# A change to a kernel

A Trainium2 kernel in raw Bass. Each change is traced through the code before it is run; then its result is given, and at the end why.

## The inputs

From the reference program:

~~~python
kernel_name = 'mk_xattn_ffn_d1_seqx_r8_e0f634'
~~~

The reference program's inputs, by name, type and shape:

~~~text
x: float32 [128, 64, 128]
ctx_1024: float32 [128, 64, 128]
mask_BxS2_bf0: bool [128, 64]
L0_xattn_Wq: float32 [128, 1024]
L0_xattn_Wk: float32 [128, 1024]
L0_xattn_Wv: float32 [128, 1024]
L0_xattn_Wo: float32 [1024, 128]
L0_xattn_bo: float32 [128]
L0_ffn_w_gate: float32 [512, 128]
L0_ffn_w_up: float32 [512, 128]
L0_ffn_w_down: float32 [128, 512]
~~~

## The kernel

This version passes the check below. Parts that the changes do not touch are left out, as marked.

~~~python
import math
from contextlib import ExitStack
import numpy as np
import concourse.bass as bass
from concourse import mybir
F32 = mybir.dt.float32
F32R = mybir.dt.float32r
BF16 = mybir.dt.bfloat16
U8 = mybir.dt.uint8
ALU = mybir.AluOpType
ACT = mybir.ActivationFunctionType
AX = mybir.AxisListType.X
AXY = mybir.AxisListType.XY
P = 128
FLT_MAX = float(np.finfo(np.float32).max)
ROUND = 1.5 * 2.0**23
EPS_LN = 1e-5
EPS_Q = 1e-5
QMAX = 127.0
def build(nc, v_mem, x, x_t, ctx_t, mask, wq, wk, wv, wo, bo, ffn_w, ident, causal, out):
    GROUPS, D, GP = x.shape[0], x.shape[3], x.shape[2]
    HP = wq.shape[1]
    H = 2 * HP
    DH = 64
    F = ffn_w.shape[2]
    FB = F // P
    TILES = GROUPS * GP
    QB, S = 4, 64
    R = P // QB
    QUADS = TILES // 2
    LAST = QUADS - 1
    BANK = 512
    SCALE = DH ** -0.5
    assert D == P and 2 * S == P and 2 * R == S and H == 16 and GP == 4 and GROUPS % 2 == 0 and F == BANK
    with ExitStack() as es:
        sb = lambda name, shape, dt=F32: es.enter_context(nc.sbuf_tensor(name, shape, dt))
        sem = lambda name: es.enter_context(nc.semaphore(name))
        ps = lambda name, n: es.enter_context(nc.psum_tensor(name, [P, n * BANK], F32))
# ... lines 39 to 44 left out
        ps_u = ps("ps_u", 1)
        banks = [ps_up[:, 0:BANK], ps_up[:, BANK:], ps_low[:, :], ps_kv[:, :],
                 ps_a[:, :], ps_b[:, :], ps_g[:, :], ps_u[:, :]]
# ... lines 48 to 56 left out
        wg_t = sb("wg_t", [P, F], BF16)
        wu_t = sb("wu_t", [P, F], BF16)
        wd_t = sb("wd_t", [P, FB, D], BF16)
        ws = sb("ws", [P, 3])
        ws_rec = sb("ws_rec", [P, 3])
        ws_half = sb("ws_half", [P, 1])
        neg_half = sb("neg_half", [P, 2])
# ... lines 64 to 87 left out
        xn2 = sb("xn2", [P, 2, D])
        xq = sb("xq", [P, 2, D])
        xq_t = sb("xq_t", [P, 2, P], BF16)
        amax2, clip2, qs2 = (sb(n, [P, 2]) for n in ("amax2", "clip2", "qs2"))
        g_half, h_scale, o_scale, qs3 = ([sb(f"{n}{i}", [P, 2]) for i in range(2)]
                                         for n in ("g_half", "h_scale", "o_scale", "qs3"))
        gated = sb("gated", [P, 2, F])
        gated_end = sb("gated_end", [P, 2, F])
        hid_t_end = sb("hid_t_end", [P, 2, FB, P], BF16)
        hid = sb("hid", [P, 2, F])
        hid_b = sb("hid_b", [P, 2, F], BF16)
        hid_t = sb("hid_t", [P, 2, FB, P], BF16)
        amax3, clip3, rec3 = (sb(n, [P, 2]) for n in ("amax3", "clip3", "rec3"))
        end_buf = kp[0][:, :, :].rearrange("p a b -> p (a b)")
        prob_up = [prob_up[:, :, :, :], end_buf[:, 0:1024].rearrange("p (c h j) -> p c h j", c=2, j=R)]
        prob_low = [prob_low[:, :, :], end_buf[:, 1024:1536].rearrange("p (h j) -> p h j", j=R)]
        prob_t = [prob_t[:, :, :], end_buf[:, 1536:3072].rearrange("p (a i) -> p a i", i=P)]
        vp = [vp[:, :, :, :, :], end_buf[:, 3072:7168].rearrange("p (b c a e) -> p b c a e", b=QB, c=2, e=D)]
        hid = [hid[:, :, :], end_buf[:, 7168:8192].rearrange("p (c f) -> p c f", f=F)]
        gated = [[gated[:, c, :] for c in range(2)], [gated_end[:, c, :] for c in range(2)]]
        hid_t = [hid_t[:, :, :, :], hid_t_end[:, :, :, :]]
        last = lambda n: n // LAST
        scratch = kp[1][:, :, :].rearrange("p a b -> p (a b)")
        cut = lambda i, n=1024: scratch[:, i * 1024:i * 1024 + n]
        mask_u8 = cut(0, 512).bitcast(U8)
# ... lines 113 to 124 left out
        const_set, absum_done, mean_ready, mean_done, tern_step = (sem(n) for n in (
            "const_set", "absum_done", "mean_ready", "mean_done", "tern_step"))
        m_ready, m_hi_done, m_lo_done, n_ready, n_hi_done, n_lo_done = (sem(n) for n in (
            "m_ready", "m_hi_done", "m_lo_done", "n_ready", "n_hi_done", "n_lo_done"))
        nsum_ready, nsum_done = sem("nsum_ready"), sem("nsum_done")
        bias_done, unseen_step = sem("bias_done"), sem("unseen_step")
        k_ready, scores_ready = sem("k_ready"), sem("scores_ready")
        wq_sum, wq_centred = sem("wq_sum"), sem("wq_centred")
        pt_ready, attn_ready, xqt_ready, gate_ready, up_ready, ht_moved, down_ready = (sem(n) for n in (
            "pt_ready", "attn_ready", "xqt_ready", "gate_ready", "up_ready", "ht_moved", "down_ready"))
        late_ready = sem("late_ready")
        ht_ready, ht_evac = sem("ht_ready"), sem("ht_evac")
        rows_ready, rows_evac = sem("rows_ready"), sem("rows_evac")
        rows_saved = [sem(f"rows_saved{i}") for i in range(2 * QB)]
        vp_loaded, vp_end = sem("vp_loaded"), sem("vp_end")
        cthi_ready, k_evac, pt_evac, xqt_evac, exp_done, tanh_done = (sem(n) for n in (
            "cthi_ready", "k_evac", "pt_evac", "xqt_evac", "exp_done", "tanh_done"))
        hq_ready = sem("hq_ready")
        ctlo_ready, biased, max_done, sum_step, ln1_step = (sem(n) for n in (
            "ctlo_ready", "biased", "max_done", "sum_step", "ln1_step"))
        x1_done, ln2_step, xq_ready, h_step, x2_done = (sem(n) for n in (
            "x1_done", "ln2_step", "xq_ready", "h_step", "x2_done"))
        latesum_done, late_added = sem("latesum_done"), sem("late_added")
        shifted, normed, rstd1_done, rstd2_done, xres_ready, hb_ready, laterep_done = (sem(n) for n in (
            "shifted", "normed", "rstd1_done", "rstd2_done", "xres_ready", "hb_ready", "laterep_done"))
        HEAD_ORDER = [8 * half + 2 * k + par for half in range(2) for par in range(2) for k in range(4)]
        SUM_STEPS, LN1_STEPS, LN2_STEPS, H_STEPS = 4, 5, 12, 10
        V_UNITS = K_UNITS = 8
        K_BANK, N_BANK = (4, 5, 6, 7), (0, 1, 2, 3)
        GATE_BANK = {(LAST - 2, 0): (7, 0), (LAST - 2, 1): (1, 2), (LAST - 1, 0): (7, 0), (LAST - 1, 1): (1, 2),
                     (LAST, 0): (6, 5), (LAST, 1): (7, 0)}
        gate_bank = lambda n, c: GATE_BANK.get((n, c), (6, 7))
        END_BANK = (3, 6, 7, 0, 1, 2, 3, 6)
# ... lines 158 to 163 left out
        FILL = "o0 o1 o2 o3 k0 k1 o4 k2 o5 k3 o6 k4 o7 k5 k6 k7"
        FIRST_FILL = [("v", 0, u) for u in range(V_UNITS)]
        def fills(n):
            own = FIRST_FILL if n == 0 else []
            if makes_k(n):
                return own + [("kv"[c == "o"], n + (c == "o"), int(u)) for c, u in (w for w in FILL.split())]
            return own + [("v", n + 1, u) for u in range(V_UNITS) if live(n + 1)]
        def evacuated(n, i):
            kind, m, u = fills(n)[i]
            return (k_evac, H + K_UNITS * m + u + 1) if kind == "k" else (rows_evac, V_UNITS * m + u + 1)
        PERIODS = range(QUADS - 2)
        block = es.enter_context(nc.Block())
        @block.sync
        def _(sp):
# ... lines 178 to 196 left out
            def load_xt(g):
                sp.wait_ge(scores_ready, 4 * (g - 1))
                sp.dma_start(xt[g % 2][:], x_t[g]).then_inc(xt_loaded[g % 2], 16)
            def load_ctx(g):
                sp.wait_ge(latesum_done, g - 1)
                sp.wait_ge(ctlo_ready, g - 1)
                sp.dma_start(ct[g % 2][:], ctx_t[g]).then_inc(ctx_loaded[g % 2], 16)
            def store(n):
                g, cols = n // 2, slice(2 * (n % 2), 2 * (n % 2) + 2)
                sp.wait_ge(x2_done, 2 * n + 2)
                sp.dma_start(out[g][:, cols, :], x1[g % 2][:, cols, :]).then_inc(stored[g % 2], 16)
            def turn_hid(n):
                for c in range(2):
                    sp.wait_ge(hb_ready, 2 * n + c + 1)
                    if n:
                        sp.wait_ge(down_ready, n)
                    sp.dma_start_transpose(hid_t[0][:, c, :, :], hid_b[:, c, :]).then_inc(ht_moved, 16)
            def save_row(n, u):
                jh, h4 = u // QB, u % QB
                if n >= 2:
                    sp.wait_ge(vp_loaded, 16 * (n - 1))
                sp.wait_ge(rows_evac, V_UNITS * n + u + 1)
                sp.dma_start(v_mem[n % 2, h4 * R:(h4 + 1) * R, :, jh, :], v_rows[u][:, :, :].rearrange("p a e -> p (a e)")).then_inc(rows_saved[u], 16)
            def load_v(n):
                if n and n < LAST:
                    sp.wait_ge(attn_ready, n)
                for u in range(V_UNITS):
                    sp.wait_ge(rows_saved[u], 16 * (n + 1))
                sp.dma_start(vp[last(n)].rearrange("p b c a e -> p (b c a e)"),
                             v_mem[n % 2].rearrange("p b c x -> p (b c x)")).then_inc(vp_loaded, 16)
            for n in PERIODS:
                g, r = n // 2, n % 2
# ... lines 229 to 248 left out
                if live(n + 1):
                    for u in range(4, V_UNITS):
                        save_row(n + 1, u)
            turn_hid(LAST - 3)
            load_v(LAST - 1)
            for jh in range(2):
                for u in range(QB * jh, QB * jh + QB):
                    save_row(LAST, u)
            for jh in range(2):
                for u in range(QB * jh, QB * jh + QB):
                    sp.wait_ge(rows_saved[u], 16 * (LAST + 1))
                sp.dma_start(vp[1][:, :, jh, :, :].rearrange("p b a e -> p b (a e)"),
                             v_mem[LAST % 2, :, :, jh, :]).then_inc(vp_end, 16)
            store(LAST - 3)
            turn_hid(LAST - 2)
            store(LAST - 2)
            turn_hid(LAST - 1)
            store(LAST - 1)
            store(LAST)
            for i in range(2):
                sp.wait_ge(stored[i], 16 * 2 * (GROUPS // 2))
        @block.tensor
        def _(pe):
            mm = nc.tensor.matmul
            def warm_up(count):
                for _ in range(count):
                    mm(ps_u[:, :], zeros[:, 0:P], zeros, start=True, stop=True)
            def make_m(half):
                pe.wait_ge(wqk_in[half], 32)
                pe.wait_ge(wq_centred, half + 1)
                for k in range(4):
                    for par in range(2):
                        r = slice(DH * par, DH * par + DH)
                        t = mm(banks[2 * half + par][:, k * P:(k + 1) * P], w_t[0][r, 4 * half + k, :],
                               w_t[1][r, 4 * half + k, :], start=True, stop=True)
                        if k == 3:
                            t.then_inc(m_ready, 1)
            pe.wait_ge(const_set, 1)
            warm_up(3)
            make_m(0)
            warm_up(1)
            def k_unit(h, par, dst):
                hi, lo = m_hi[:, h % 2, h // 2, :], m_lo[:, h % 2, h // 2, :]
                mm(dst, hi, ct_hi[par][:], start=True, stop=False)
                mm(dst, hi, ct_lo[par][:], start=False, stop=False)
                mm(dst, lo, ct_hi[par][:], start=False, stop=True).then_inc(k_ready, 1)
            def heads_of(w, h4):
                return w[:, h4 % 2, QB * (h4 // 2):QB * (h4 // 2) + QB, :].rearrange("p a e -> p (a e)")
            def v_unit(n, u, dst):
                par, col = n // 2 % 2, (2 * (n % 2) + u // QB) * P
                cols = slice(col, col + P)
                hi, lo = heads_of(n_hi, u % QB), heads_of(n_lo, u % QB)
                mm(dst, ct_hi[par][:, cols], hi, start=True, stop=False)
                mm(dst, ct_lo[par][:, cols], hi, start=False, stop=False)
                mm(dst, ct_hi[par][:, cols], lo, start=False, stop=True).then_inc(rows_ready, 1)
            def make_n(half):
                pe.wait_ge(wvo_in, 32)
                for k in range(4):
                    for par in range(2):
                        r, a = slice(DH * par, DH * par + DH), 2 * k + half
                        t = mm(banks[N_BANK[2 * half + par]][:, k * P:(k + 1) * P], w_t[2][r, a, :], wo_sb[r, a, :],
                               start=True, stop=True)
                        if k == 3:
                            t.then_inc(n_ready, 1)
# ... lines 313 to 327 left out
            def sum_n():
                for a in range(HP):
                    t = mm(ps_a[:, 0:D], w_t[2][:, a, :], wo_sb[:, a, :], start=(a == 0), stop=(a == HP - 1))
                t.then_inc(nsum_ready, 1)
            def mean_weights():
                pe.wait_ge(absum_done, 3)
                pe.wait_ge(const_set, 4)
                mm(ps_g[:, 0:3], ones_sb, f_sum, start=True, stop=True).then_inc(mean_ready, 1)
            def fill(n, i):
# ... lines 337 to 354 left out
                else:
                    v_unit(m, u, banks[fill_bank(n, i)])
            def fill_end(n, u):
                if u >= 6:
                    pe.wait_ge(rows_evac, V_UNITS * n + u - 5)
                elif u >= 3:
                    pe.wait_ge(biased, 3 * n + 2 + u // 5)
                elif u:
                    pe.wait_ge(h_step, H_STEPS * (n - 3) + 4)
                else:
                    pe.wait_ge(*evacuated(n - 2, len(fills(n - 2)) - 1))
                v_unit(n, u, banks[END_BANK[u]])
            def scores(n):
                g, r0, par = n // 2, n % 2, n // 2 % 2
                if r0 == 0:
                    pe.wait_ge(k_evac, H * g + H // 2)
                    pe.wait_ge(xt_loaded[par], 16 * (g // 2 + 1))
                if n == 0:
                    pe.wait_ge(n_lo_done, 2)
                elif n == LAST:
                    pe.wait_ge(biased, 3 * n - 1)
                else:
                    pe.wait_ge(*evacuated(n - 1, len(fills(n - 1)) - 3))
                part = 2 - r0
                w = H // part
                for c in range(part):
                    if c:
                        pe.wait_ge(k_evac, H * g + H)
                    for half in range(2):
                        for r in range(QB):
                            rows = slice(2 * r0 * P + r * R, 2 * r0 * P + r * R + R)
                            key = (2 * r0 + half) * P + r * R
                            col = half * BANK + c * w * R
                            t = mm(ps_up[r * R:(r + 1) * R, col:col + w * R], xt[par][:, rows],
                                   kp[par][:, c * w:(c + 1) * w, key:key + R], start=True, stop=True)
                t.then_inc(scores_ready, 1)
                if n == 0:
                    pe.wait_ge(n_lo_done, 3)
                elif n == LAST:
                    pe.wait_ge(biased, 3 * n)
                elif n:
                    pe.wait_ge(*evacuated(n - 1, len(fills(n - 1)) - 2))
                for r in range(QB):
                    rows = slice((2 * r0 + 1) * P + r * R, (2 * r0 + 1) * P + r * R + R)
                    key = 2 * r0 * P + r * R
                    t = mm(ps_low[r * R:(r + 1) * R, :], xt[par][:, rows],
                           kp[par][:, :, key:key + R], start=True, stop=True)
                t.then_inc(scores_ready, 1)
            def attend(n):
                pe.wait_ge(pt_evac, 3 * n + 3)
                if n == LAST:
                    pe.wait_ge(vp_end, 32)
                else:
                    pe.wait_ge(vp_loaded, 16 * (n + 1))
                if n and n < LAST:
                    pe.wait_ge(x1_done, n)
                    pe.wait_ge(xqt_evac, n)
                dst, pt, w = out_bank(n), prob_t[last(n)], vp[last(n)]
                for a in range(HP):
                    for r in range(QB):
                        t = mm(dst[r * R:(r + 1) * R, 0:D], pt[:, a, r * R:(r + 1) * R], w[:, r, a // QB, a % QB, :],
                               start=(a == 0), stop=(a == HP - 1))
                for a in range(QB):
                    for r in range(QB):
                        t = mm(dst[r * R:(r + 1) * R, D:2 * D], pt[:, HP + a, r * R:(r + 1) * R], w[:, r, 0, a, :],
                               start=(a == 0), stop=(a == QB - 1))
                t.then_inc(attn_ready, 1)
            def turn_hid(n, c):
                pe.wait_ge(hq_ready, 2 * n + c + 1)
                for k in range(FB):
                    t = nc.tensor.transpose(banks[1 + c][:, k * P:(k + 1) * P], hid[1][:, c, k * P:(k + 1) * P], id_sb[:])
                t.then_inc(ht_ready, 1)
            def keep_clock(n, step, count):
                pe.wait_ge(h_step, H_STEPS * n + step)
                for _ in range(count):
                    mm(banks[3], xq_t[:, 0, :], wg_t[:], start=True, stop=True)
            def down(n):
                if n == LAST:
                    pe.wait_ge(ht_evac, 2)
                else:
                    pe.wait_ge(ht_moved, 32 * n + 32)
                if n == LAST - 2:
                    pe.wait_ge(x1_done, n + 2)
                    pe.wait_ge(xqt_evac, n + 2)
                elif n > LAST - 2:
                    pe.wait_ge(x2_done, 2 * n)
                for c in range(2):
                    for k in range(FB):
                        t = mm(down_bank(n)[:, c * D:(c + 1) * D], hid_t[last(n)][:, c, k, :], wd_t[:, k, :], start=(k == 0), stop=(k == FB - 1))
                t.then_inc(down_ready, 1)
            def late(n):
                if n == 0:
                    pe.wait_ge(nsum_done, 1)
                pe.wait_ge(laterep_done, n // 2 + 1)
                col = (2 + last(n)) * D
                mm(ps_b[:, col:col + D], late_rep[:, n % 2 * QB:n % 2 * QB + QB, :].rearrange("p b i -> p (b i)"), n_sum[:],
                   start=True, stop=True).then_inc(late_ready, 1)
            def transpose_xq(n):
                for c in range(2):
                    pe.wait_ge(xq_ready, 2 * n + c + 1)
                    t = nc.tensor.transpose(out_bank(n)[:, (2 + c) * D:(3 + c) * D], xq[:, c, :], id_sb[:])
                t.then_inc(xqt_ready, 1)
            def gate_up(n, c):
                g_bank, u_bank = gate_bank(n, c)
                if c == 0:
                    pe.wait_ge(xqt_evac, n + 1)
                    if n == 0:
                        pe.wait_ge(tern_step, 9)
                if n == LAST:
                    pe.wait_ge(*((pt_evac, 3 * n + 3), (h_step, H_STEPS * (n - 1) + 2))[c])
                elif n == LAST - 1 and c == 0:
                    pe.wait_ge(h_step, H_STEPS * (n - 1) + 4)
                elif n == LAST - 2:
                    pe.wait_ge(rows_evac, V_UNITS * LAST + 4 + 2 * c)
                elif c == 0 and n:
                    pe.wait_ge(h_step, H_STEPS * (n - 1) + 4)
                elif c == 1 and n < LAST - 2:
                    pe.wait_ge(h_step, H_STEPS * n + 1)
                mm(banks[g_bank], xq_t[:, c, :], wg_t[:], start=True, stop=True).then_inc(gate_ready, 1)
                if c == 1 and n < LAST - 2:
                    pe.wait_ge(h_step, H_STEPS * n + 2)
                mm(banks[u_bank], xq_t[:, c, :], wu_t[:], start=True, stop=True).then_inc(up_ready, 1)
            def prob_transposes(n, part):
                src = (prob_low if part == 2 else prob_up)[last(n)]
                flat = (src if part == 2 else src[:, part, :, :]).rearrange("p h j -> p (h j)")
                pe.wait_ge(normed, 3 * n + part + 1)
                if n == LAST:
                    pe.wait_ge(pt_evac, 3 * n - 2 + part)
                elif part == 0:
                    pe.wait_ge(late_added, n + 1 + n // (LAST - 1))
                    if live(n, 2):
                        pe.wait_ge(x2_done, 2 * (n - 2) + 2)
                elif n == LAST - 1:
                    pe.wait_ge(rows_evac, V_UNITS * LAST + 6 + part)
                elif part == 1:
                    pe.wait_ge(nsum_done, 1)
                    if n:
                        pe.wait_ge(xqt_evac, n)
                        pe.wait_ge(x1_done, n)
                else:
                    pe.wait_ge(pt_evac, 3 * n + 1)
                for k in range(4):
                    t = nc.tensor.transpose(banks[pt_bank(n, part)][:, k * P:(k + 1) * P], flat[:, k * P:(k + 1) * P], id_sb[:])
                t.then_inc(pt_ready, 1)
# ... lines 499 to 524 left out
                    prob_transposes(n, 0)
                if live(n):
                    prob_transposes(n, 1)
                if live(n, 1):
                    gate_up(n - 1, 1)
                for i in range(12, 16):
                    fill(n, i)
                if live(n):
                    prob_transposes(n, 2)
            A, B = LAST - 1, LAST
            scores(A)
            attend(A - 1)
            scores(B)
            fill_end(B, 0)
            fill_end(B, 1)
            fill_end(B, 2)
            fill_end(B, 3)
            fill_end(B, 4)
            fill_end(B, 5)
            late(A)
            late(B)
            down(A - 2)
            transpose_xq(A - 1)
            fill_end(B, 6)
            fill_end(B, 7)
            gate_up(A - 1, 0)
            gate_up(A - 1, 1)
            prob_transposes(A, 0)
            prob_transposes(A, 1)
            prob_transposes(A, 2)
            attend(A)
            prob_transposes(B, 0)
            prob_transposes(B, 1)
            prob_transposes(B, 2)
            attend(B)
            transpose_xq(A)
            gate_up(A, 0)
            gate_up(A, 1)
            down(A - 1)
            transpose_xq(B)
            gate_up(B, 0)
            gate_up(B, 1)
            keep_clock(A, 5, 4)
            keep_clock(B, 2, 6)
            keep_clock(B, 4, 5)
            keep_clock(B, 5, 3)
            down(A)
            turn_hid(B, 0)
            turn_hid(B, 1)
            down(B)
        @block.scalar
        def _(act):
            copy = lambda dst, src, **kw: nc.scalar.activation(dst, src, ACT.Copy, **kw)
            flat = lambda t: t.rearrange("p a d -> p (a d)")
            def round_ctx(g):
                act.wait_ge(ctx_loaded[g % 2], 16 * (g // 2 + 1))
                copy(ct_hi[g % 2][:], ct[g % 2][:]).then_inc(cthi_ready, 1)
            round_ctx(0)
            def take_m(k):
                act.wait_ge(m_ready, k + 1)
                copy(flat(m_hi[:, k % 2, 4 * (k // 2):4 * (k // 2) + 4, :]), banks[k], scale=SCALE).then_inc(m_hi_done, 1)
            take_m(0)
            take_m(1)
            def take_k(par, h, n, bank):
                act.wait_ge(k_ready, n)
                copy(kp[par][:, h, :].rearrange("p (c b j) -> p c b j", b=QB, j=R),
                     banks[bank].rearrange("p (c j b) -> p c b j", b=QB, j=R)).then_inc(k_evac, 1)
            def take_n(k):
                act.wait_ge(n_ready, k + 1)
                copy(flat(n_hi[:, k % 2, 4 * (k // 2):4 * (k // 2) + 4, :]), banks[N_BANK[k]]).then_inc(n_hi_done, 1)
            for n, h in enumerate(HEAD_ORDER):
                take_k(0, h, n + 1, K_BANK[n % 4])
# ... lines 597 to 604 left out
            round_ctx(1)
            def exponential(n, c):
                act.wait_ge(shifted, 2 * n + c + 1)
                t = (prob_up, prob_low)[c][last(n)]
                nc.scalar.activation(t, t, ACT.Exp).then_inc(exp_done, 1)
            def take_n_sum():
                act.wait_ge(nsum_ready, 1)
                copy(n_sum[:], ps_a[:, 0:D], scale=1.0 / (S * R)).then_inc(nsum_done, 1)
            def take_row(n, u, bank):
                act.wait_ge(rows_ready, V_UNITS * n + u + 1)
                if n:
                    act.wait_ge(rows_saved[u], 16 * n)
                copy(flat(v_rows[u][:, :, :]), banks[bank]).then_inc(rows_evac, 1)
            def take(n, i):
                i += len(FIRST_FILL) if n == 0 else 0
                if i >= len(fills(n)):
                    return
                kind, m, u = fills(n)[i]
                if kind == "k":
                    take_k((m // 2 + 1) % 2, 8 * (m % 2) + u, H + K_UNITS * m + u + 1, i % 4)
                else:
                    take_row(m, u, fill_bank(n, i))
            def round_hid(n, c):
                act.wait_ge(h_step, H_STEPS * n + 9)
                copy(hid[last(n)][:, c, :], hid[last(n)][:, c, :], scale=qs3[last(n)][:, c:c + 1], bias=ROUND).then_inc(hq_ready, 1)
            def take_xq(n):
                act.wait_ge(xqt_ready, n + 1)
                copy(xq_t[:, :, :].rearrange("p c i -> p (c i)"), out_bank(n)[:, 2 * D:4 * D],
                     bias=-ROUND).then_inc(xqt_evac, 1)
            def take_hid(c):
                act.wait_ge(ht_ready, c + 1)
                copy(flat(hid_t[1][:, c, :, :]), banks[1 + c], bias=-ROUND).then_inc(ht_evac, 1)
            def tanh(n, c):
                act.wait_ge(gate_ready, 2 * n + c + 1)
                act.wait_ge(ln2_step, LN2_STEPS * n + 11)
                nc.scalar.activation(gated[last(n)][c], banks[gate_bank(n, c)[0]], ACT.Tanh, scale=g_half[last(n)][:, c:c + 1]).then_inc(tanh_done, 1)
            def take_probs(n, part):
                act.wait_ge(pt_ready, 3 * n + part + 1)
                copy(flat(prob_t[last(n)][:, 4 * part:4 * part + 4, :]), banks[pt_bank(n, part)]).then_inc(pt_evac, 1)
            for n in PERIODS:
                if live(n, 2):
                    round_hid(n - 2, 0)
                    round_hid(n - 2, 1)
                if n == 0:
                    for i in range(-V_UNITS, -2):
                        take(0, i)
                    exponential(0, 0)
                    take(0, -2)
# ... lines 653 to 676 left out
                if live(n, 1):
                    tanh(n - 1, 1)
                take(n, 12)
                if live(n) and n % 2 == 1 and n // 2 + 2 < GROUPS:
                    round_ctx(n // 2 + 2)
                for i in range(13, 16):
                    take(n, i)
                if live(n):
                    take_probs(n, 2)
            A, B = LAST - 1, LAST
            round_hid(A - 2, 0)
            round_hid(A - 2, 1)
            exponential(A, 0)
            exponential(A, 1)
            take_row(B, 0, END_BANK[0])
            take_row(B, 1, END_BANK[1])
            take_row(B, 2, END_BANK[2])
            take_row(B, 3, END_BANK[3])
            exponential(B, 0)
            take_row(B, 4, END_BANK[4])
            exponential(B, 1)
            take_row(B, 5, END_BANK[5])
            take_xq(A - 1)
            take_row(B, 6, END_BANK[6])
            take_row(B, 7, END_BANK[7])
            tanh(A - 1, 0)
            tanh(A - 1, 1)
            take_probs(A, 0)
            take_probs(A, 1)
            take_probs(A, 2)
            round_hid(A - 1, 0)
            round_hid(A - 1, 1)
            take_probs(B, 0)
            take_probs(B, 1)
            take_probs(B, 2)
            take_xq(A)
            tanh(A, 0)
            tanh(A, 1)
            take_xq(B)
            tanh(B, 0)
            tanh(B, 1)
            round_hid(A, 0)
# ... lines 719 to 724 left out
        def _(dve):
            v = nc.vector
            v.memset(zeros, 0.0).then_inc(const_set, 1)
            v.memset(ones_sb, 1.0).then_inc(const_set, 1)
            v.memset(neg_half[:], -0.5).then_inc(const_set, 1)
            v.memset(neg_round[:], -ROUND).then_inc(const_set, 1)
            flat = lambda t: t.rearrange("p a d -> p (a d)")
            n_part = QUADS // 4
            def make_bias(k):
                quads = slice(k * n_part, (k + 1) * n_part)
                masked = mask_u8[:, k * n_part * S:(k + 1) * n_part * S].rearrange("p (n j) -> p n j", j=S)
                v.scalar_tensor_tensor(bias_up[:, quads, :], masked, -FLT_MAX,
                                       causal_sb[:, 0:S].rearrange("p (o j) -> p o j", o=1).broadcast_to([P, n_part, S]),
                                       ALU.mult, ALU.min).then_inc(bias_done, 1)
                v.scalar_tensor_tensor(bias_low[:, quads, :], masked[:, :, 0:R], -FLT_MAX,
                                       causal_sb[:, S:].rearrange("p (o j) -> p o j", o=1).broadcast_to([P, n_part, R]),
                                       ALU.mult, ALU.min).then_inc(bias_done, 1)
            def centre_wq(half):
                dve.wait_ge(wqk_in[half], 32)
                w = w_t[1][:, 4 * half:4 * half + 4, :]
                v.tensor_reduce(wq_mean[:, 4 * half:4 * half + 4], w, AX, ALU.add).then_inc(wq_sum, 1)
                dve.wait_ge(wq_sum, half + 1)
                v.scalar_tensor_tensor(w, wq_mean[:, 4 * half:4 * half + 4].rearrange("p (a o) -> p a o", o=1).broadcast_to([P, 4, D]),
                                       -1.0 / D, w, ALU.mult, ALU.add).then_inc(wq_centred, 1)
            def ln1_stats(m):
                g = m // 2
                dve.wait_ge(xres_loaded[g % 2], 16 * (g // 2 + 1))
                for c in range(2):
                    v.bn_stats(st1[:, c, :], x_res[g % 2][:, 2 * (m % 2) + c, :]).then_inc(ln1_step, 1)
                for c in range(2):
                    dve.wait_ge(ln1_step, LN1_STEPS * m + c + 1)
                    v.bn_aggr(mv1[:, c, :], st1[:, c, :]).then_inc(ln1_step, 1)
                dve.wait_ge(ln1_step, LN1_STEPS * m + 4)
                v.tensor_scalar(ve1[:], mv1[:, :, 1], EPS_LN, None, ALU.add).then_inc(ln1_step, 1)
            def sum_ctx(g):
                dve.wait_ge(ctx_loaded[g % 2], 16 * (g // 2 + 1))
                v.tensor_reduce(late_sum[g % 2][:].rearrange("p (r b) -> p r b", b=QB),
                                ct[g % 2][:].rearrange("p (r c j b) -> p r c b j", c=2, b=QB, j=R)[:, :, 1, :, :], AX,
                                ALU.add).then_inc(latesum_done, 1)
            def low_part(dst, src, hi, factor, done):
                v.scalar_tensor_tensor(flat(dst), src, factor, flat(hi).bitcast(F32),
                                       ALU.mult, ALU.subtract).then_inc(done, 1)
            def m_low(k):
                dve.wait_ge(m_hi_done, k + 1)
                half = slice(4 * (k // 2), 4 * (k // 2) + 4)
                low_part(m_lo[:, k % 2, half, :], banks[k], m_hi[:, k % 2, half, :], SCALE, m_lo_done)
            def n_low(k):
                dve.wait_ge(n_hi_done, k + 1)
                half = slice(4 * (k // 2), 4 * (k // 2) + 4)
                low_part(n_lo[:, k % 2, half, :], banks[N_BANK[k]], n_hi[:, k % 2, half, :], 1.0, n_lo_done)
# ... lines 775 to 796 left out
            def sum_weights():
                dve.wait_ge(ffn_in, 48)
                for w in range(3):
                    v.tensor_reduce(f_sum[:, w:w + 1], tern[w], AX, ALU.add, apply_absolute_value=True).then_inc(absum_done, 1)
            def make_ternary():
# ... lines 802 to 807 left out
                for w, dst in enumerate((wg_t[:, :], wu_t[:, :], flat(wd_t[:, :, :]))):
                    v.tensor_scalar(tern[w], tern[w], ws_rec[:, w:w + 1], ROUND, ALU.mult, ALU.add).then_inc(tern_step, 1)
                    dve.wait_ge(tern_step, 3 * w + 1)
                    v.tensor_scalar(tern[w], tern[w], ROUND, 1.0, ALU.subtract, ALU.min).then_inc(tern_step, 1)
                    dve.wait_ge(tern_step, 3 * w + 2)
                    v.tensor_scalar(dst, tern[w], -1.0, None, ALU.max).then_inc(tern_step, 1)
            by_head = [t.rearrange("p c h j -> p h c j") for t in prob_up]
            def shift_scores(n):
                dve.wait_ge(rstd1_done, n + 1)
                dve.wait_ge(scores_ready, 2 * n + 1)
                for c in range(2):
                    v.scalar_tensor_tensor(prob_up[last(n)][:, c, :, :], banks[c].rearrange("p (h j) -> p h j", j=R), rs1[:, 0:1],
                                           bias_up[:, n:n + 1, c * R:(c + 1) * R].broadcast_to([P, H, R]),
                                           ALU.mult, ALU.add).then_inc(biased, 1)
                dve.wait_ge(scores_ready, 2 * n + 2)
                v.scalar_tensor_tensor(prob_low[last(n)], ps_low[:, :].rearrange("p (h j) -> p h j", j=R), rs1[:, 1:2],
                                       bias_low[:, n:n + 1, :].broadcast_to([P, H, R]), ALU.mult, ALU.add).then_inc(biased, 1)
                dve.wait_ge(biased, 3 * n + 2)
                v.tensor_reduce(row_max[last(n)][:, 0, :], by_head[last(n)], AXY, ALU.max).then_inc(max_done, 1)
                dve.wait_ge(biased, 3 * n + 3)
                v.tensor_reduce(row_max[last(n)][:, 1, :], prob_low[last(n)], AX, ALU.max).then_inc(max_done, 1)
            def sum_rows(n, c):
                dve.wait_ge(exp_done, 2 * n + c + 1)
                if c == 0:
                    v.tensor_reduce(row_sum[last(n)][:, 0, :], by_head[last(n)], AXY, ALU.add).then_inc(sum_step, 1)
                else:
                    v.tensor_reduce(row_sum[last(n)][:, 1, :], prob_low[last(n)], AX, ALU.add).then_inc(sum_step, 1)
            def invert_sums(n):
                dve.wait_ge(sum_step, SUM_STEPS * n + 2)
                v.tensor_scalar(row_sum[last(n)][:, 1, :], row_sum[last(n)][:, 1, :], unseen[:, n:n + 1], None, ALU.add).then_inc(sum_step, 1)
                dve.wait_ge(sum_step, SUM_STEPS * n + 3)
                v.reciprocal(row_rec[last(n)][:, :, :], row_sum[last(n)][:, :, :]).then_inc(sum_step, 1)
            def first_residual(n):
                g, cols = n // 2, slice(2 * (n % 2), 2 * (n % 2) + 2)
                x1_n = x1[g % 2][:, cols, :]
                if g >= 2:
                    dve.wait_ge(stored[g % 2], 16 * 2 * (g // 2))
                dve.wait_ge(attn_ready, n + 1)
                dve.wait_ge(late_added, n + 1)
                v.tensor_tensor(x1_n, out_bank(n)[:, 0:2 * D].rearrange("p (c d) -> p c d", d=D), x_res[g % 2][:, cols, :],
                                ALU.add).then_inc(x1_done, 1)
                dve.wait_ge(x1_done, n + 1)
                for c in range(2):
                    v.bn_stats(st2[:, c, :], x1_n[:, c, :]).then_inc(ln2_step, 1)
                for c in range(2):
                    dve.wait_ge(ln2_step, LN2_STEPS * n + c + 1)
                    v.bn_aggr(mv2[:, c, :], st2[:, c, :]).then_inc(ln2_step, 1)
                dve.wait_ge(ln2_step, LN2_STEPS * n + 4)
                v.tensor_scalar(ve2[:], mv2[:, :, 1], EPS_LN, None, ALU.add).then_inc(ln2_step, 1)
            def quantise_x(n):
                g, f = n // 2, LN2_STEPS * n
                x1_n = x1[g % 2][:, 2 * (n % 2):2 * (n % 2) + 2, :]
                dve.wait_ge(rstd2_done, n + 1)
                for c in range(2):
                    v.tensor_scalar(xn2[:, c, :], x1_n[:, c, :], mv2[:, c, 0:1], rs2[:, c:c + 1],
                                    ALU.subtract, ALU.mult).then_inc(ln2_step, 1)
                dve.wait_ge(ln2_step, f + 7)
                v.tensor_reduce(amax2[:], xn2[:], AX, ALU.max, apply_absolute_value=True).then_inc(ln2_step, 1)
                dve.wait_ge(ln2_step, f + 8)
                v.tensor_scalar(clip2[:], amax2[:], EPS_Q, 1.0 / QMAX, ALU.max, ALU.mult).then_inc(ln2_step, 1)
                dve.wait_ge(ln2_step, f + 9)
                v.reciprocal(qs2[:], clip2[:]).then_inc(ln2_step, 1)
                v.tensor_scalar(g_half[last(n)][:], clip2[:], ws_half[:], None, ALU.mult).then_inc(ln2_step, 1)
                dve.wait_ge(ln2_step, f + 10)
                if n:
                    dve.wait_ge(xqt_ready, n)
                for c in range(2):
                    v.tensor_scalar(xq[:, c, :], xn2[:, c, :], qs2[:, c:c + 1], ROUND,
                                    ALU.mult, ALU.add).then_inc(xq_ready, 1)
                dve.wait_ge(ln2_step, f + 11)
                v.scalar_tensor_tensor(h_scale[last(n)][:], g_half[last(n)][:], ws[:, 1:2], clip2[:], ALU.mult, ALU.mult).then_inc(ln2_step, 1)
            def gate_hid(n, c):
                f = H_STEPS * n + 2 * c
                g_bank, u_bank = gate_bank(n, c)
                gat = gated[last(n)][c]
                dve.wait_ge(tanh_done, 2 * n + c + 1)
                v.scalar_tensor_tensor(gat, gat, 1.0, banks[g_bank], ALU.add, ALU.mult).then_inc(h_step, 1)
                dve.wait_ge(h_step, f + 1)
                dve.wait_ge(up_ready, 2 * n + c + 1)
                if n and n < LAST:
                    dve.wait_ge(hb_ready, 2 * (n - 1) + c + 1)
                v.tensor_tensor(hid[last(n)][:, c, :], gat, banks[u_bank], ALU.mult).then_inc(h_step, 1)
            def scale_hid(n):
                f = H_STEPS * n
                dve.wait_ge(h_step, f + 4)
                v.tensor_reduce(amax3[:], hid[last(n)], AX, ALU.max, apply_absolute_value=True).then_inc(h_step, 1)
                dve.wait_ge(h_step, f + 5)
                dve.wait_ge(ln2_step, LN2_STEPS * n + 12)
                v.tensor_tensor(clip3[:], amax3[:], h_scale[last(n)][:], ALU.mult).then_inc(h_step, 1)
                dve.wait_ge(h_step, f + 6)
                v.tensor_scalar(clip3[:], clip3[:], EPS_Q, None, ALU.max).then_inc(h_step, 1)
                dve.wait_ge(h_step, f + 7)
                v.reciprocal(rec3[:], clip3[:]).then_inc(h_step, 1)
                dve.wait_ge(h_step, f + 8)
                v.scalar_tensor_tensor(qs3[last(n)][:], rec3[:], QMAX, h_scale[last(n)][:], ALU.mult, ALU.mult).then_inc(h_step, 1)
                v.tensor_scalar(o_scale[last(n)][:], clip3[:], ws[:, 2:3], 1.0 / QMAX, ALU.mult, ALU.mult).then_inc(h_step, 1)
            def second_residual(n):
                dve.wait_ge(down_ready, n + 1)
                dve.wait_ge(h_step, H_STEPS * n + 10)
                for c in range(2):
                    o = x1[n // 2 % 2][:, 2 * (n % 2) + c, :]
                    v.scalar_tensor_tensor(o, down_bank(n)[:, c * D:(c + 1) * D], o_scale[last(n)][:, c:c + 1], o,
                                           ALU.mult, ALU.add).then_inc(x2_done, 1)
            def add_late(n):
                g = n // 2
                o = x_res[g % 2][:, 2 * (n % 2) + 1, :]
                dve.wait_ge(late_ready, n + 1)
                dve.wait_ge(xres_ready, n + 1)
                col = (2 + last(n)) * D
                v.scalar_tensor_tensor(o, ps_b[:, col:col + D], unseen[:, n:n + 1], o, ALU.mult, ALU.add).then_inc(late_added, 1)
            for n in PERIODS:
                if live(n):
# ... lines 920 to 939 left out
                    gate_hid(n - 1, 0)
                if live(n, 1):
                    gate_hid(n - 1, 1)
                    scale_hid(n - 1)
                if n == 0:
                    make_ternary()
            A, B = LAST - 1, LAST
            shift_scores(A)
            ln1_stats(B)
            first_residual(A - 1)
            shift_scores(B)
            sum_rows(A, 0)
            quantise_x(A - 1)
            sum_rows(A, 1)
            second_residual(A - 2)
            add_late(A)
            invert_sums(A)
            add_late(B)
            sum_rows(B, 0)
            sum_rows(B, 1)
            invert_sums(B)
            gate_hid(A - 1, 0)
            gate_hid(A - 1, 1)
            scale_hid(A - 1)
            first_residual(A)
            quantise_x(A)
            first_residual(B)
            quantise_x(B)
            gate_hid(A, 0)
            gate_hid(A, 1)
            second_residual(A - 1)
# ... lines 971 to 977 left out
        def _(pool):
            p = nc.gpsimd
            def rstd(dst, src, done):
                p.tensor_tensor(dst[:], src[:], neg_half[:], ALU.pow).then_inc(done, 1)
            def residual(n):
                g, cols = n // 2, slice(2 * (n % 2), 2 * (n % 2) + 2)
                pool.wait_ge(rstd1_done, n + 1)
                p.tensor_tensor(x_res[g % 2][:, cols, :], x_res[g % 2][:, cols, :],
                                bo_sb[:].rearrange("p (o d) -> p o d", o=1).broadcast_to([P, 2, D]),
                                ALU.add).then_inc(xres_ready, 1)
            def spread_late(g):
                pool.wait_ge(latesum_done, g + 1)
                if g:
                    pool.wait_ge(late_ready, 2 * g)
                p.tensor_copy(late_rep[:], late_sum[g % 2][:].rearrange("p (b o) -> p b o", o=1)
                              .broadcast_to([P, 2 * QB, R])).then_inc(laterep_done, 1)
            def rstd1(m):
                pool.wait_ge(ln1_step, LN1_STEPS * m + 5)
                rstd(rs1, ve1, rstd1_done)
            def rows(t, heads, keys):
                return t.rearrange("p (h o) -> p h o", o=1).broadcast_to([P, heads, keys])
            pool.wait_ge(const_set, 4)
            rstd1(0)
            spread_late(0)
            pool.wait_ge(bo_in, 16)
            residual(0)
            def split_ctx(g):
                pool.wait_ge(cthi_ready, g + 1)
                p.tensor_tensor(ct_lo[g % 2][:], ct[g % 2][:], ct_hi[g % 2][:].bitcast(F32), ALU.subtract).then_inc(ctlo_ready, 1)
            def lift_hid(n):
                for c in range(2):
                    pool.wait_ge(hq_ready, 2 * n + c + 1)
                    if n:
                        pool.wait_ge(ht_moved, 32 * n)
                    p.tensor_tensor(hid_b[:, c, :], hid[0][:, c, :], neg_round[:].broadcast_to([P, F]), ALU.add).then_inc(hb_ready, 1)
            def lower_upper(n):
                up, top = prob_up[last(n)], row_max[last(n)]
                pool.wait_ge(max_done, 2 * n + 1)
                p.tensor_tensor(up, up, top[:, 0, :].rearrange("p (c h o) -> p c h o", c=1, o=1)
                                .broadcast_to([P, 2, H, R]), ALU.subtract).then_inc(shifted, 1)
            def lower_lower(n):
                low, top = prob_low[last(n)], row_max[last(n)]
                pool.wait_ge(max_done, 2 * n + 2)
                p.tensor_tensor(low, low, rows(top[:, 1, :], H, R), ALU.subtract).then_inc(shifted, 1)
            def normalise(n):
                up, low, rec = prob_up[last(n)], prob_low[last(n)], row_rec[last(n)]
                pool.wait_ge(sum_step, SUM_STEPS * n + 4)
                for half in range(2):
                    p.tensor_tensor(up[:, half, :, :], up[:, half, :, :],
                                    rows(rec[:, 0, :], H, R), ALU.mult).then_inc(normed, 1)
                p.tensor_tensor(low, low, rows(rec[:, 1, :], H, R), ALU.mult).then_inc(normed, 1)
            def rstd2(n):
                pool.wait_ge(ln2_step, LN2_STEPS * n + 5)
                rstd(rs2, ve2, rstd2_done)
# ... lines 1032 to 1050 left out
            A, B = LAST - 1, LAST
# ... lines 1052 to 1065 left out
def kernel(**inputs):
# ... lines 1067 to 1070 left out
    B, S, D = x.shape
    R, QB = S // 2, 2 * P // S
# ... lines 1073 to 1092 left out
    args = [nc.dram_tensor(name, a.shape, mybir.dt.from_np(a.dtype), kind="ExternalInput").ap() for name, a in arrays.items()]
    out = nc.dram_tensor("out", arrays["in_x"].shape, F32, kind="ExternalOutput").ap()
    v_mem = nc.dram_tensor("v_mem", [2, P, QB, 2, QB * D], F32, kind="Internal").ap()
# ... lines 1096 to 1100 left out
~~~

## The check

Each version is built for the chip and then run in the instruction-level simulator with its race detector on. The run must end, and the outputs must be finite and agree with the reference within bounds. A version can fail by a data race, a semaphore race, a deadlock, NaN or inf, wrong values, a read of memory that it has not written, or a refusal by the build. The simulator fills memory that was never written with NaN and refuses most reads of bytes that still belong to an earlier tile.

## Change 1, to the kernel above

~~~diff
--- before.py
+++ after.py
@@ -97,6 +97,7 @@
         hid = sb("hid", [P, 2, F])
         hid_b = sb("hid_b", [P, 2, F], BF16)
         hid_t = sb("hid_t", [P, 2, FB, P], BF16)
+        silu_in = sb("silu_in", [P, 1])
         amax3, clip3, rec3 = (sb(n, [P, 2]) for n in ("amax3", "clip3", "rec3"))
         end_buf = kp[0][:, :, :].rearrange("p a b -> p (a b)")
         prob_up = [prob_up[:, :, :, :], end_buf[:, 0:1024].rearrange("p (c h j) -> p c h j", c=2, j=R)]
@@ -136,7 +137,7 @@
         ht_ready, ht_evac = sem("ht_ready"), sem("ht_evac")
         rows_ready, rows_evac = sem("rows_ready"), sem("rows_evac")
         rows_saved = [sem(f"rows_saved{i}") for i in range(2 * QB)]
-        vp_loaded, vp_end = sem("vp_loaded"), sem("vp_end")
+        vp_loaded = sem("vp_loaded")
         cthi_ready, k_evac, pt_evac, xqt_evac, exp_done, tanh_done = (sem(n) for n in (
             "cthi_ready", "k_evac", "pt_evac", "xqt_evac", "exp_done", "tanh_done"))
         hq_ready = sem("hq_ready")
@@ -258,7 +259,7 @@
                 for u in range(QB * jh, QB * jh + QB):
                     sp.wait_ge(rows_saved[u], 16 * (LAST + 1))
                 sp.dma_start(vp[1][:, :, jh, :, :].rearrange("p b a e -> p b (a e)"),
-                             v_mem[LAST % 2, :, :, jh, :]).then_inc(vp_end, 16)
+                             v_mem[LAST % 2, :, :, jh, :]).then_inc(vp_loaded, 16)
             store(LAST - 3)
             turn_hid(LAST - 2)
             store(LAST - 2)
@@ -402,10 +403,7 @@
                 t.then_inc(scores_ready, 1)
             def attend(n):
                 pe.wait_ge(pt_evac, 3 * n + 3)
-                if n == LAST:
-                    pe.wait_ge(vp_end, 32)
-                else:
-                    pe.wait_ge(vp_loaded, 16 * (n + 1))
+                pe.wait_ge(vp_loaded, 16 * (n + 1 + last(n)))
                 if n and n < LAST:
                     pe.wait_ge(x1_done, n)
                     pe.wait_ge(xqt_evac, n)
@@ -428,6 +426,9 @@
                 pe.wait_ge(h_step, H_STEPS * n + step)
                 for _ in range(count):
                     mm(banks[3], xq_t[:, 0, :], wg_t[:], start=True, stop=True)
+            def fill_clock(n, bank, count):
+                for _ in range(count):
+                    mm(banks[bank], xq_t[:, 0, :], wg_t[:], start=True, stop=True)
             def down(n):
                 if n == LAST:
                     pe.wait_ge(ht_evac, 2)
@@ -534,24 +535,26 @@
             A, B = LAST - 1, LAST
             scores(A)
             attend(A - 1)
-            scores(B)
             fill_end(B, 0)
             fill_end(B, 1)
             fill_end(B, 2)
+            scores(B)
             fill_end(B, 3)
             fill_end(B, 4)
             fill_end(B, 5)
+            fill_end(B, 6)
+            fill_end(B, 7)
             late(A)
             late(B)
             down(A - 2)
+            fill_clock(A, 7, 4)
+            prob_transposes(A, 0)
+            fill_clock(A, 7, 3)
             transpose_xq(A - 1)
-            fill_end(B, 6)
-            fill_end(B, 7)
+            prob_transposes(A, 1)
+            prob_transposes(A, 2)
             gate_up(A - 1, 0)
             gate_up(A - 1, 1)
-            prob_transposes(A, 0)
-            prob_transposes(A, 1)
-            prob_transposes(A, 2)
             attend(A)
             prob_transposes(B, 0)
             prob_transposes(B, 1)
@@ -568,9 +571,9 @@
             keep_clock(B, 2, 6)
             keep_clock(B, 4, 5)
             keep_clock(B, 5, 3)
-            down(A)
             turn_hid(B, 0)
             turn_hid(B, 1)
+            down(A)
             down(B)
         @block.scalar
         def _(act):
@@ -627,6 +630,9 @@
             def round_hid(n, c):
                 act.wait_ge(h_step, H_STEPS * n + 9)
                 copy(hid[last(n)][:, c, :], hid[last(n)][:, c, :], scale=qs3[last(n)][:, c:c + 1], bias=ROUND).then_inc(hq_ready, 1)
+            def load_silu():
+                act.wait_ge(const_set, 1)
+                nc.scalar.activation(silu_in[:], silu_in[:], ACT.Silu)
             def take_xq(n):
                 act.wait_ge(xqt_ready, n + 1)
                 copy(xq_t[:, :, :].rearrange("p c i -> p (c i)"), out_bank(n)[:, 2 * D:4 * D],
@@ -637,7 +643,8 @@
             def tanh(n, c):
                 act.wait_ge(gate_ready, 2 * n + c + 1)
                 act.wait_ge(ln2_step, LN2_STEPS * n + 11)
-                nc.scalar.activation(gated[last(n)][c], banks[gate_bank(n, c)[0]], ACT.Tanh, scale=g_half[last(n)][:, c:c + 1]).then_inc(tanh_done, 1)
+                kind = ACT.Silu if n >= LAST - 2 else ACT.Tanh
+                nc.scalar.activation(gated[last(n)][c], banks[gate_bank(n, c)[0]], kind, scale=g_half[last(n)][:, c:c + 1]).then_inc(tanh_done, 1)
             def take_probs(n, part):
                 act.wait_ge(pt_ready, 3 * n + part + 1)
                 copy(flat(prob_t[last(n)][:, 4 * part:4 * part + 4, :]), banks[pt_bank(n, part)]).then_inc(pt_evac, 1)
@@ -686,24 +693,25 @@
             A, B = LAST - 1, LAST
             round_hid(A - 2, 0)
             round_hid(A - 2, 1)
-            exponential(A, 0)
-            exponential(A, 1)
             take_row(B, 0, END_BANK[0])
             take_row(B, 1, END_BANK[1])
             take_row(B, 2, END_BANK[2])
+            exponential(A, 0)
+            exponential(A, 1)
             take_row(B, 3, END_BANK[3])
+            take_row(B, 4, END_BANK[4])
+            take_row(B, 5, END_BANK[5])
             exponential(B, 0)
-            take_row(B, 4, END_BANK[4])
+            take_row(B, 6, END_BANK[6])
             exponential(B, 1)
-            take_row(B, 5, END_BANK[5])
+            take_row(B, 7, END_BANK[7])
+            load_silu()
+            take_probs(A, 0)
             take_xq(A - 1)
-            take_row(B, 6, END_BANK[6])
-            take_row(B, 7, END_BANK[7])
+            take_probs(A, 1)
+            take_probs(A, 2)
             tanh(A - 1, 0)
             tanh(A - 1, 1)
-            take_probs(A, 0)
-            take_probs(A, 1)
-            take_probs(A, 2)
             round_hid(A - 1, 0)
             round_hid(A - 1, 1)
             take_probs(B, 0)
@@ -867,7 +875,8 @@
                 v.tensor_scalar(clip2[:], amax2[:], EPS_Q, 1.0 / QMAX, ALU.max, ALU.mult).then_inc(ln2_step, 1)
                 dve.wait_ge(ln2_step, f + 9)
                 v.reciprocal(qs2[:], clip2[:]).then_inc(ln2_step, 1)
-                v.tensor_scalar(g_half[last(n)][:], clip2[:], ws_half[:], None, ALU.mult).then_inc(ln2_step, 1)
+                g_scale = ws[:, 0:1] if n >= LAST - 2 else ws_half[:]
+                v.tensor_scalar(g_half[last(n)][:], clip2[:], g_scale, None, ALU.mult).then_inc(ln2_step, 1)
                 dve.wait_ge(ln2_step, f + 10)
                 if n:
                     dve.wait_ge(xqt_ready, n)
@@ -875,18 +884,22 @@
                     v.tensor_scalar(xq[:, c, :], xn2[:, c, :], qs2[:, c:c + 1], ROUND,
                                     ALU.mult, ALU.add).then_inc(xq_ready, 1)
                 dve.wait_ge(ln2_step, f + 11)
-                v.scalar_tensor_tensor(h_scale[last(n)][:], g_half[last(n)][:], ws[:, 1:2], clip2[:], ALU.mult, ALU.mult).then_inc(ln2_step, 1)
+                if n >= LAST - 2:
+                    v.tensor_scalar(h_scale[last(n)][:], clip2[:], ws[:, 1:2], None, ALU.mult).then_inc(ln2_step, 1)
+                else:
+                    v.scalar_tensor_tensor(h_scale[last(n)][:], g_half[last(n)][:], ws[:, 1:2], clip2[:], ALU.mult, ALU.mult).then_inc(ln2_step, 1)
             def gate_hid(n, c):
                 f = H_STEPS * n + 2 * c
                 g_bank, u_bank = gate_bank(n, c)
                 gat = gated[last(n)][c]
                 dve.wait_ge(tanh_done, 2 * n + c + 1)
-                v.scalar_tensor_tensor(gat, gat, 1.0, banks[g_bank], ALU.add, ALU.mult).then_inc(h_step, 1)
-                dve.wait_ge(h_step, f + 1)
+                if n < LAST - 2:
+                    v.scalar_tensor_tensor(gat, gat, 1.0, banks[g_bank], ALU.add, ALU.mult).then_inc(h_step, 1)
+                    dve.wait_ge(h_step, f + 1)
                 dve.wait_ge(up_ready, 2 * n + c + 1)
                 if n and n < LAST:
                     dve.wait_ge(hb_ready, 2 * (n - 1) + c + 1)
-                v.tensor_tensor(hid[last(n)][:, c, :], gat, banks[u_bank], ALU.mult).then_inc(h_step, 1)
+                v.tensor_tensor(hid[last(n)][:, c, :], gat, banks[u_bank], ALU.mult).then_inc(h_step, 1 if n < LAST - 2 else 2)
             def scale_hid(n):
                 f = H_STEPS * n
                 dve.wait_ge(h_step, f + 4)
@@ -949,12 +962,12 @@
             first_residual(A - 1)
             shift_scores(B)
             sum_rows(A, 0)
-            quantise_x(A - 1)
             sum_rows(A, 1)
+            invert_sums(A)
             second_residual(A - 2)
             add_late(A)
-            invert_sums(A)
             add_late(B)
+            quantise_x(A - 1)
             sum_rows(B, 0)
             sum_rows(B, 1)
             invert_sums(B)
~~~

### Trace

1. Hunks in order.
- `silu_in` [P, 1] F32 is allocated.
- `vp_end` is removed, and the two last V DMAs now increment `vp_loaded`.
- `attend` waits `vp_loaded >= 16 * (n + 1 + last(n))`.
- `fill_clock` is new and writes bank 7 from `xq_t` and `wg_t`.
- The PE tail is reordered: `scores(B)` follows `fill_end(B, 2)`, `fill_end` 6 and 7 come earlier, the transposes of A come before `gate_up(A - 1)`, and `turn_hid(B)` precedes `down(A)`.
- `load_silu` is new on ACT. `tanh` uses Silu for n >= LAST - 2, and the ACT tail is reordered.
- DVE: `g_scale`, `h_scale`, `gate_hid` with increments of 2, and the tail order.

2. Silu arithmetic. The old form is (tanh(g·s/2) + 1)·g, scaled through `g_half` = clip2·ws/2. The new form is silu(g·s) with s = clip2·ws[0], which already contains the factor g·s. `h_scale` therefore becomes clip2·ws[1], which drops one scale. For n = LAST - 3 and below both old forms remain. The values agree.

3. Step counts. For n >= LAST - 2, `gate_hid` increments `h_step` by 2 once, so c=0 reaches 10n+2 and c=1 reaches 10n+4. `scale_hid` waits f + 4, which holds. `gate_up(LAST, 1)` waits 10(LAST-1)+2, which is the c=0 product of A and is reached after its read of bank 5 or 0. `h_step` 10n+1 is waited on only for n < LAST - 2. `h_scale` still increments `ln2_step` to f+12. It no longer reads `g_half`, and clip2 is ready through the wait at f+9. The counts hold.

4. Does the clip2 scalar product satisfy operand rules? `ws[:, 0:1]` and `clip2` are both F32 in SBUF, and a [P, 1] scalar is legal on VectorE. No fault here.

5. PE tail banks. `END_BANK` is 3, 6, 7, 0, 1, 2, 3, 6. `fill_end(B, 2)` writes bank 7, and ACT reads it in `take_row(B, 2)`, which raises `rows_evac` to 8·LAST+3. After it, and after the `biased` waits of `scores(B)`, the PE waits are:
- `fill_end` 3, 4: `biased` 3·LAST+2. `fill_end` 5: `biased` 3·LAST+3.
- `fill_end` 6: `rows_evac` 8·LAST+1. `fill_end` 7: 8·LAST+2.
- `late`: `laterep_done`. `down(A - 2)`: n = LAST-3, only `ht_moved`.

Then `fill_clock(A, 7, 4)` writes bank 7 with no wait of its own, and its parameter n is unused. Is 8·LAST+3 implied by another route? `biased` comes from DVE `shift_scores(B)`, which precedes `sum_rows(A, 0)`, the first DVE wait on an ACT exponential of A. `ht_moved` belongs to the hidden rows of A - 2, rounded before `take_row(B, 0)` on ACT. The printed lines give no edge from `take_row(B, 2)` to `fill_clock`. Pool lines 1052-1065 are left out, so the place of the last `spread_late` is not visible. In practice the copy is likely to be finished long before, since `fill_end` 3 waits for DVE work, but the formal order is open. The same bank and quadrants carry a collision risk, by the Trainium skill's PSUM page. This remains a candidate B.

6. `gate_up(A - 1, 0)` writes banks 7 and 0 after `rows_evac` 8·LAST+4, and c=1 writes banks 1 and 2 after +6. Both cover units 2, 3 and 4, 5. `pt_bank` is left out, so the banks of the moved transposes are not guessed.

7. `vp_loaded`. `load_v(LAST - 1)` brings the count from 16(LAST-1) to 16·LAST. SP then runs `save_row(LAST, u)`, which waits only `16 * (n - 1)` = 16(LAST-1), and issues two DMAs on the same semaphore. Can the end DMAs be issued before `load_v(LAST - 1)` has landed? They wait `rows_saved` 16(LAST+1), driven by `fill_end` and `take_row`, which precede `attend(A)` on PE. Nothing waits for 16·LAST in between. `attend(A)` waits 16·LAST, and partial engine increments of three DMAs could fill that value only if the end DMAs were issued before `load_v(LAST - 1)` had landed. The DMA page of the Trainium skill warns of exactly this mix for DMAs in flight that share a semaphore. `attend(B)` waits 16(LAST+2), the full total, and is unambiguous. The wait of `attend(A)` is a candidate C.

8. The new Silu warm-up: `nc.scalar.activation(silu_in[:], silu_in[:], ACT.Silu)`. Input and output are the same [P, 1] F32 bytes. Who writes them before this read? `silu_in` is a fresh `sb(...)` allocation. The only preceding wait is `const_set >= 1`, raised by `v.memset(zeros, 0.0)`. The other constant memsets target `ones_sb`, `neg_half[:]` and `neg_round[:]`. The name is new in this diff, so no unchanged left-out line can name it, and no added line writes it. The view `zeros` existed before `silu_in` did, so it cannot alias it by name. The wait orders a different buffer, and the ACT engine reads 4 bytes in each of 128 partitions that were never written. The simulator holds NaN there. This happens on every schedule.

9. ACT order for deadlock. `take_row(B, 0..2)` follow `fill_end` 0..2, which precede `scores(B)`. `exponential(A)` needs `shift_scores(A)`, already fed by `scores(A)`. `take_row(B, 3..5)` need `biased` of B, which needs `scores(B)`. That in turn needs only `biased` 3·LAST-1 and 3·LAST from A. `fill_end` 6 and 7 need counts +1 and +2. `load_silu` then follows `take_row(B, 7)`, then `take_probs(A, 0)` before `take_xq(A - 1)`, matching the PE order. `turn_hid(B)` before `down(A)` needs `hq_ready` of B. DVE lines 971-977 are left out, so that end order is only partly visible. No printed cycle appears, and `load_silu` is reached.

10. Weighing. Two defects stand: the unwritten read in `load_silu` and bank 7 in `fill_clock`; the wait in `attend(A)` is a candidate. The bank 7 access depends on formal ordering, and its copy is likely over in time. The `vp_loaded` wait comes later, since `attend(A)` follows `take_probs(A, 0..2)`, which ACT issues behind `load_silu`. The unwritten read is certain on every schedule and is met before `attend(A)`. The forecast is a failure on a read of never-written memory, with a data race as the nearest alternative.

Verdict before the run: it reads memory that it has not written, or goes out of bounds (chance of passing: 3 in 100).

### Result

The version failed with a data race.

~~~text
PsumBankConflict: PSUM bank conflict (core 0): PE WRITE(ps_u) and the earlier Activation READ(ps_u) both use PSUM bank 7, partitions 0-31, and nothing orders them: the earlier instruction is Activation instruction #827 and engine PE is only synchronized with Activation instructions through #826.
Prior Instruction I-9291 : ACT Activation wait:S[rows_saved2]>=496 out=[dt.float32@v_rows2_set:[[512, 128], [1, 512]]] in=[dt.float32@ps_u_set:[[512, 128], [1, 512]], 0, 1, 0] func=ActivationFunctionType.Copy  update:S[rows_evac]++1
Current Instruction I-7094 :  PE Matmult out=[dt.float32@ps_u_set:[[512, 128], [1, 512]]] in=[dt.bfloat16@wg_t_set:[[512, 128], [1, 512]], dt.bfloat16@xq_t_set:[[256, 128], [1, 128]]] start_tensor_calc=True stop_tensor_calc=True tile_size=(128, 128) tile_position=(0, 0) 
~~~

## Trying a fix

Step 5 found it: Activation #827, waiting rows_saved2 >= 496, is `take_row(B, 2)`; PE is synchronized through #826. `fill_clock` needs `rows_evac` 8·LAST+3. Steps 7 and 8 name two more points: `vp_loaded` gets an SP wait, and `load_silu` a written input.

~~~diff
--- before.py
+++ after.py
@@ -256,4 +256,5 @@
                 for u in range(QB * jh, QB * jh + QB):
                     save_row(LAST, u)
+            sp.wait_ge(vp_loaded, 16 * LAST)
             for jh in range(2):
                 for u in range(QB * jh, QB * jh + QB):
@@ -428,4 +429,5 @@
                     mm(banks[3], xq_t[:, 0, :], wg_t[:], start=True, stop=True)
             def fill_clock(n, bank, count):
+                pe.wait_ge(rows_evac, V_UNITS * LAST + 3)
                 for _ in range(count):
                     mm(banks[bank], xq_t[:, 0, :], wg_t[:], start=True, stop=True)
@@ -632,6 +634,6 @@
                 copy(hid[last(n)][:, c, :], hid[last(n)][:, c, :], scale=qs3[last(n)][:, c:c + 1], bias=ROUND).then_inc(hq_ready, 1)
             def load_silu():
-                act.wait_ge(const_set, 1)
-                nc.scalar.activation(silu_in[:], silu_in[:], ACT.Silu)
+                act.wait_ge(const_set, 3)
+                nc.scalar.activation(silu_in[:], neg_half[:, 0:1], ACT.Silu)
             def take_xq(n):
                 act.wait_ge(xqt_ready, n + 1)
~~~

PE now waits for count 251, raised by the bank 7 copy, which needs nothing PE issues later. The last V loads increment `vp_loaded` only after 496 has arrived, so the wait of `attend(A)` is exact. The Silu warm-up reads `neg_half`, complete at `const_set` 3. No count or space grows. The remaining risk is the moved transposes of A, whose banks lie in left-out lines and which now precede the `xqt_evac` wait of `gate_up(A - 1, 0)`. Chance of passing: 70 in 100.

The patched version passed the check.

The pass confirms that waiting for count 251 orders the bank 7 writes; the patched version was not run on a chip. The patch cures the reported fault and keeps the filler matmuls, but they can no longer overlap `take_row(B, 2)`. The `load_silu` hunk follows from printed lines.

## Why change 1 failed

The deciding rule is in the message and on the Trainium skill's PSUM page: TensorE writing while ScalarE reads one bank and quadrant raises `PSUM_COLLISION`, and the reader mostly gets wrong data. A chip is exposed whenever the two overlap. How often they would is not run.

In the earlier kernel the next write of bank 7 after `fill_end(B, 2)` that the printed lines show was `gate_up(A - 1, 0)`; the banks of `down_bank` and `out_bank` are left out. Its wait for `V_UNITS * LAST + 4` protected the copy.

The trace in hindsight. Step 5 found the pair, and step 10 ranked it wrongly. Step 5 called the copy "likely to be finished long before", and step 10 repeated "likely over in time". The checker asks for a chain of waits, not elapsed time. The strongest PE wait on `rows_evac`, 250, and the copy's count, 251, both already in step 5, decided it.

Step 10 also never placed the read in `load_silu` against `fill_clock`, only against `attend(A)`. On ACT, `load_silu` stands behind `exponential(B, 0)`, `exponential(B, 1)` and `take_row(B, 7)`, so PE could reach bank 7 first, as the result shows.

Step 8's unwritten read is real by the printed code, and the patched version no longer has it. For step 7's candidate the patched version adds an SP wait for `vp_loaded` 496. The unwritten read was not run alone.

Step 3's "bank 5 or 0" should read bank 0.

To carry over. When a write into a PSUM bank is added or moved, find the last access of each other engine to the same bank and quadrants, and the semaphore value that it raises. Require a wait on the writing engine for that value, or another chain of waits that puts the write after the access; do not discount a missing edge because the access is probably done.
